# A change to a kernel

A Trainium2 kernel in Tile for eight cores. Each change is traced through the code before it is run; then its result is given, and at the end why.

## The inputs

From the reference program:

~~~python
kernel_name = 'mk_macaron_d1_jaxref_r8_b293f8'
~~~

The reference program's inputs, by name, type and shape, before any split over the cores:

~~~text
L0_attn_x: bfloat16 [2, 2048, 128]
L0_attn_rope_cos: bfloat16 [508, 4]
L0_attn_rope_sin: bfloat16 [508, 4]
L0_attn_wq: bfloat16 [128, 128]
L0_attn_wk: bfloat16 [128, 128]
L0_attn_wv: bfloat16 [128, 128]
L0_attn_wo: bfloat16 [128, 128]
L0_attn_q_norm_w: bfloat16 [8]
L0_attn_k_norm_w: bfloat16 [8]
L0_ffn_gate_w: bfloat16 [8, 128]
L0_ffn_w_gate: bfloat16 [8, 128, 176]
L0_ffn_w_up: bfloat16 [8, 128, 176]
L0_ffn_w_down: bfloat16 [8, 176, 128]
L0_ffn_sw_gate: bfloat16 [128, 176]
L0_ffn_sw_up: bfloat16 [128, 176]
L0_ffn_sw_down: bfloat16 [176, 128]
L0_ffn_shared_gate_w: bfloat16 [1, 128]
~~~

## The kernel

This version passes the check below.

~~~python
import math
import numpy as np
import ml_dtypes
import concourse.tile as tile
import concourse.bass as bass
from concourse import mybir
A = mybir.ActivationFunctionType
O = mybir.AluOpType
AX = mybir.AxisListType
BF = mybir.dt.bfloat16
F16 = mybir.dt.float16
F32 = mybir.dt.float32
I32 = mybir.dt.int32
GROUPS = [list(range(8))]
NCH = 13
SHIFT = 50.0
BG = 1.8
def input_shard_spec():
    return {}
def _selector():
    s = np.zeros((9, NCH * 128), np.float32)
    for i in range(1584):
        s[i // 176, i] = 1.0
    return s.astype(ml_dtypes.bfloat16)
def _rope_pad():
    t = np.zeros((64, 8), np.float32)
    t[:, 0:4] = 1.0
    return t.astype(ml_dtypes.bfloat16)
class Kern:
    def __init__(self, tc, ins, outs, cp, wp, pp):
        self.tc, self.nc, self.ins, self.out = tc, tc.nc, ins, outs[0]
        self.cp, self.wp, self.pp = cp, wp, pp
    def ps(self, tag, shape, dt, name):
        return self.pp.tile(shape, dt, name=name, tag=tag, bufs=3 if tag == "S" else 1)
    def identity(self):
        nc, cp = self.nc, self.cp
        ones = self.ones = cp.tile([128, 128], F32, name="ones")
        nc.gpsimd.memset(ones[:], 1.0)
        self.mhalf = cp.tile([128, 64], F32, name="mhalf")
        nc.gpsimd.memset(self.mhalf[:], -0.5)
        warm = cp.tile([128, 1], F32, name="warm")
        nc.scalar.activation(warm[:], ones[:, 0:1], A.Silu)
        self.id32 = cp.tile([128, 128], F32, name="id32")
        nc.gpsimd.affine_select(out=self.id32[:], in_=ones[:], compare_op=O.is_equal, fill=0.0, base=0,
                                pattern=[[-1, 128]], channel_multiplier=1)
        self.id16 = cp.tile([128, 128], F16, name="id16")
        nc.gpsimd.tensor_copy(self.id16[:], self.id32[:])
        self.idb = cp.tile([128, 128], BF, name="idb")
        nc.gpsimd.tensor_copy(self.idb[:], self.id32[:])
    def consts(self):
        nc, cp, ins = self.nc, self.cp, self.ins
        with self.tc.high_priority():
            self.identity()
        self.x0 = []
        warm = self.pewarm = cp.tile([128, 512], BF, name="pe_warm")
        nc.vector.memset(warm[:], 0.0)
        pw = self.ps("S", [128, 2, 512], F32, "pe_warm_out")
        for _ in range(16):
            nc.tensor.matmul(pw[:, 0, :], warm[:, 0:128], warm[:], start=True, stop=True)
        pid = nc.sync.partition_id()
        for h in range(2):
            xb = cp.tile([128, 2, 128], BF, name=f"xb{h}")
            x = ins["L0_attn_x"]
            nc.sync.dma_start(out=xb[0:64, 0, :], in_=x[h, bass.ds(pid * 64, 64), :])
            nc.sync.dma_start(out=xb[64:128, 0, :], in_=x[h, bass.ds(pid * 64 + 1536, 64), :])
            nc.sync.dma_start(out=xb[:, 1, :], in_=x[h, bass.ds(pid * 128 + 512, 128), :])
            self.x0.append(xb)
        gw = self.gw = cp.tile([9, 128], BF, name="gw")
        nc.scalar.dma_start(out=gw[0:8, :], in_=ins["L0_ffn_gate_w"][:, :])
        nc.scalar.dma_start(out=gw[8:9, :], in_=ins["L0_ffn_shared_gate_w"][:, :])
        self.wg = cp.tile([128, NCH * 128], BF, name="wg")
        self.wu = cp.tile([128, NCH * 128], BF, name="wu")
        for w, a, b in ((self.wg, "L0_ffn_w_gate", "L0_ffn_sw_gate"), (self.wu, "L0_ffn_w_up", "L0_ffn_sw_up")):
            eng = nc.scalar if w is self.wg else nc.sync
            eng.dma_start(out=w[:, 0:1408].rearrange("p (e i) -> p e i", e=8), in_=ins[a].rearrange("e h i -> h e i"))
            eng.dma_start(out=w[:, 1408:1584], in_=ins[b][:, :])
        self.sel = cp.tile([128, NCH * 128], BF, name="sel")
        nc.vector.memset(self.sel[:], 0.0)
        selt = self.nc.inline_tensor(_selector(), name="selt")
        nc.gpsimd.dma_start(out=self.sel[0:9, :], in_=selt[:, :])
        self.wd = cp.tile([128, NCH, 128], BF, name="wd")
        nc.sync.dma_start(out=self.wd[:, 0:11, :], in_=ins["L0_ffn_w_down"].rearrange("e i h -> (e i) h").rearrange("(c p) h -> p c h", p=128))
        nc.scalar.dma_start(out=self.wd[:, 11, :], in_=ins["L0_ffn_sw_down"][0:128, :])
        nc.scalar.dma_start(out=self.wd[0:48, 12, :], in_=ins["L0_ffn_sw_down"][128:176, :])
        wraw = self.wraw = cp.tile([128, 4, 128], BF, name="wraw")
        for i, n in enumerate(("wq", "wk", "wv", "wo")):
            (nc.sync if i % 2 else nc.scalar).dma_start(out=wraw[:, i, :], in_=ins["L0_attn_" + n][:, :])
        nw = cp.tile([128, 2, 8], BF, name="nw")
        for i, n in enumerate(("q_norm_w", "k_norm_w")):
            nc.gpsimd.dma_start(out=nw[:, i, :], in_=ins["L0_attn_" + n][:].unsqueeze(0).broadcast_to([128, 8]))
        dram = self.nc.dram_tensor("rope_tab", [512, 8], BF)
        padt = self.nc.inline_tensor(_rope_pad(), name="rope_pad")
        nc.gpsimd.dma_start(out=dram[0:4, :], in_=padt[0:4, :])
        nc.gpsimd.dma_start(out=dram[4:512, 0:4], in_=ins["L0_attn_rope_cos"][:, :])
        nc.gpsimd.dma_start(out=dram[4:512, 4:8], in_=ins["L0_attn_rope_sin"][:, :])
        pidg = nc.gpsimd.partition_id()
        rb = cp.tile([128, 8], BF, name="rb")
        nc.gpsimd.dma_start(out=rb[0:64, :], in_=padt[:, :])
        nc.gpsimd.dma_start(out=rb[64:128, :], in_=dram[bass.ds(pidg * 64, 64), :])
        self.cos = cp.tile([128, 8], F32, name="cos")
        self.sin = cp.tile([128, 8], F32, name="sin")
        c4 = self.cos[:].rearrange("p (d two) -> p d two", two=2)
        s4 = self.sin[:].rearrange("p (d two) -> p d two", two=2)
        for i in range(2):
            nc.gpsimd.tensor_copy(c4[:, :, i], rb[:, 0:4])
        nc.gpsimd.tensor_scalar(s4[:, :, 0], rb[:, 4:8], -1.0, None, op0=O.mult)
        nc.gpsimd.tensor_copy(s4[:, :, 1], rb[:, 4:8])
        self.wqk = cp.tile([128, 2, 16, 8], F32, name="wqk")
        nc.gpsimd.tensor_scalar(self.wqk[:, 0], nw[:, 0:1, :].broadcast_to([128, 16, 8]), 1.0 / math.sqrt(8.0), None, op0=O.mult)
        nc.gpsimd.tensor_copy(self.wqk[:, 1], nw[:, 1:2, :].broadcast_to([128, 16, 8]))
        self.wcos = cp.tile([128, 2, 16, 8], F32, name="wcos")
        self.wsin = cp.tile([128, 2, 16, 8], F32, name="wsin")
        for a in range(2):
            nc.gpsimd.tensor_tensor(self.wcos[:, a], self.wqk[:, a], self.cos[:].unsqueeze(1).broadcast_to([128, 16, 8]), op=O.mult)
            for i in range(2):
                nc.gpsimd.tensor_tensor(self.wsin[:, a, :, i::2], self.wqk[:, a, :, 1 - i::2], self.sin[:, i::2].unsqueeze(1).broadcast_to([128, 16, 4]), op=O.mult)
        self.qtok, self.ktok, self.vown, self.kall, self.vall, self.kown = [], [], [], [], [], []
        for h in range(2):
            q = cp.tile([128, 2, 4, 4, 32], F16, name=f"qtok{h}")
            k = cp.tile([128, 2, 2, 4, 32], F16, name=f"ktok{h}")
            v = cp.tile([128, 2, 16, 9], F16, name=f"vown{h}")
            nc.gpsimd.memset(q[:], 0.0)
            nc.gpsimd.memset(k[:], 0.0)
            nc.gpsimd.memset(k[:, :, :, :, 16], 1.0)
            nc.gpsimd.memset(v[:, :, :, 8], 1.0)
            self.qtok.append(q)
            self.ktok.append(k)
            self.vown.append(v)
            self.kown.append(cp.tile([128, 2, 256], F16, name=f"kown{h}"))
            self.kall.append(cp.tile([128, 8, 2, 256], F16, name=f"kall{h}"))
            self.vall.append(cp.tile([128, 8, 2 * 16 * 9], F16, name=f"vall{h}"))
        self.cTs = [cp.tile([128, 256], F16, name=f"cT{i}") for i in range(2)]
        self.qz = [cp.tile([128, 4, 4, 64], F16, name=f"qz{i}") for i in range(2)]
        for z in self.cTs + self.qz:
            nc.gpsimd.memset(z[:], 0.0)
        self.nc_ = 0
        self.hold = self.tail = False
        self.gwT = None
    def prep_gate(self):
        nc, cp, gw = self.nc, self.cp, self.gw
        pt = self.ps("pv", [128, 9], BF, "pt_gw")
        nc.tensor.transpose(pt[:], gw[:], self.idb[0:9, 0:9])
        self.gwT = cp.tile([128, 9], BF, name="gwT")
        nc.vector.tensor_copy(self.gwT[:, 0:8], pt[:, 0:8])
        nc.vector.tensor_scalar(self.gwT[:, 8:9], pt[:, 8:9], 0.5, None, op0=O.mult)
    def prep_weights(self):
        nc, cp, wraw = self.nc, self.cp, self.wraw
        pw = self.ps("pv", [128, 4, 128], BF, "pt_w")
        for i in range(4):
            nc.tensor.transpose(pw[:, i, :], wraw[:, i, :], self.idb[:])
        self.wqkvo = cp.tile([128, 512], BF, name="wqkvo")
        nc.vector.tensor_copy(self.wqkvo[:], pw[:].rearrange("p a b -> p (a b)"))
    def rsqrt(self, x, scale, eps, n, pre, power=False, pool=True):
        nc, wp = self.nc, self.wp
        v = wp.tile([128, n], F32, name=pre + "_rv", tag=f"rs_v{n}", bufs=2)
        nc.vector.tensor_scalar(v[:], x, scale, eps, op0=O.mult, op1=O.add)
        y = wp.tile([128, n], F32, name=pre + "_rs", tag=f"rs_y{n}", bufs=2)
        if power:
            nc.gpsimd.tensor_tensor(y[:], v[:], self.mhalf[:, 0:n], op=O.pow)
            return y
        sh = wp.tile([128, n], I32, name=pre + "_sh", tag=f"rs_sh{n}", bufs=2)
        nc.vector.tensor_scalar(sh[:], v[:].bitcast(I32), 1, None, op0=O.logical_shift_right)
        nc.vector.tensor_scalar(y[:].bitcast(I32), sh[:], -1.0, float(0x5F3759DF), op0=O.mult, op1=O.add)
        t = wp.tile([128, n], F32, name=pre + "_t", tag=f"rs_t{n}", bufs=2)
        if n > 2 and pool:
            g = nc.gpsimd
            for _ in range(2):
                g.tensor_tensor(t[:], y[:], y[:], op=O.mult)
                g.tensor_tensor(t[:], t[:], v[:], op=O.mult)
                g.tensor_scalar(t[:], t[:], -0.5, 1.5, op0=O.mult, op1=O.add)
                g.tensor_tensor(y[:], y[:], t[:], op=O.mult)
            return y
        for _ in range(2):
            nc.vector.tensor_tensor(t[:], y[:], y[:], op=O.mult)
            nc.vector.scalar_tensor_tensor(t[:], v[:], -0.5, t[:], op0=O.mult, op1=O.mult)
            nc.vector.scalar_tensor_tensor(y[:], t[:], 1.5, y[:], op0=O.add, op1=O.mult)
        return y
    def ln_steps(self, x, pre, split, res):
        nc, wp = self.nc, self.wp
        g = nc.gpsimd
        st = wp.tile([128, 2, 6], F32, name=pre + "_st", tag="ln_st", bufs=2)
        mv = wp.tile([128, 2, 2], F32, name=pre + "_mv", tag="ln_mv", bufs=2)
        for j in range(2):
            nc.vector.bn_stats(st[:, j, :], x[:, j, :])
        yield 0.5
        for j in range(2):
            nc.vector.bn_aggr(mv[:, j, :], st[:, j, :])
        rs = self.rsqrt(mv[:, :, 1], 1.0, 1e-5, 2, pre, True)
        yield 1.0
        hi = wp.tile([128, 2, 128], F16, name=pre + "_hi", tag="ln_hi", bufs=2)
        if not split:
            for j in range(2):
                nc.vector.tensor_scalar(hi[:, j, :], x[:, j, :], mv[:, j, 0:1], rs[:, j:j + 1], op0=O.subtract, op1=O.mult)
            res.append((hi, None))
            yield 0.5
            return
        xn = wp.tile([128, 2, 128], F32, name=pre + "_xn", tag="ln_xn", bufs=2)
        for j in range(2):
            nc.vector.tensor_scalar(xn[:, j, :], x[:, j, :], mv[:, j, 0:1], rs[:, j:j + 1], op0=O.subtract, op1=O.mult)
        yield 0.5
        nc.vector.tensor_copy(hi[:], xn[:])
        lo = wp.tile([128, 2, 128], F16, name=pre + "_lo", tag="ln_lo", bufs=2)
        g.tensor_tensor(lo[:], xn[:], hi[:], op=O.subtract)
        res.append((hi, lo))
        yield 1.0
    def gating(self, lg, pre, bg, tag="m"):
        nc, wp = self.nc, self.wp
        e = nc.gpsimd if bg else nc.vector
        t8 = wp.tile([128, 2, 8], F32, name=pre + "_t8", tag="f_t8", bufs=2)
        for j in range(2):
            nc.vector.max(t8[:, j, :], lg[:, j, 0:8])
        yield 0.4
        nb = wp.tile([128, 2], F32, name=pre + "_nb", tag="f_nb", bufs=2)
        e.tensor_tensor(nb[:], t8[:, :, 0], t8[:, :, 1], op=O.add)
        e.tensor_scalar(nb[:], nb[:], -0.5, None, op0=O.mult)
        e.memset(t8[:, :, 2:8], 3.0e38)
        yield 0.7 * bg
        rp = wp.tile([128, 2, 8], F32, name=pre + "_rp", tag="f_rp", bufs=2)
        for j in range(2):
            nc.vector.match_replace(rp[:, j, :], t8[:, j, :], lg[:, j, 0:8], -3.0e38)
        mk = wp.tile([128, 2, 9], F32, name=pre + "_mk", tag="f_mk", bufs=2)
        e.memset(mk[:], 1.0)
        nc.vector.tensor_tensor(mk[:, :, 0:8], rp[:], lg[:, :, 0:8], op=O.not_equal)
        th = wp.tile([128, 2, 9], F32, name=pre + "_th", tag="f_th", bufs=2)
        for j in range(2):
            nc.scalar.activation(th[:, j, 0:8], lg[:, j, 0:8], A.Tanh, bias=nb[:, j:j + 1], scale=1.0)
        nc.scalar.activation(th[:, :, 8], lg[:, :, 8], A.Tanh)
        yield 2.0 * bg
        yield 2.0 * bg
        c = wp.tile([128, 2, 9], F16, name=pre + "_c", tag="f_c", bufs=2)
        nc.vector.scalar_tensor_tensor(c[:], th[:], 1.0, mk[:], op0=O.add, op1=O.mult)
        yield 0.5
        pc = self.ps(tag, [9, 256], F16, pre + "_pc")
        for j in range(2):
            nc.tensor.transpose(pc[:, j * 128:(j + 1) * 128], c[:, j, :], self.id16[:])
        self.cT = self.cTs[self.nc_ % 2]
        self.nc_ += 1
        nc.vector.tensor_copy(self.cT[0:9, :], pc[:])
        yield 0.5
    def spread(self, cT, pre):
        nc = self.nc
        d = nc.dram_tensor(pre + "_cd", [9, 256], F16)
        nc.sync.dma_start(out=d[:, :], in_=cT[0:9, :])
        cb = self.cp.tile([128, NCH, 256], F16, name=pre + "_cb")
        for e in range(9):
            a, end = 176 * e, 176 * e + 176
            while a < end:
                n = min(end, (a // 128 + 1) * 128) - a
                nc.sync.dma_start(out=cb[a % 128:a % 128 + n, a // 128, :], in_=d[e:e + 1, :].broadcast_to([n, 256]))
                a += n
        return cb
    def ffn_bg(self, x, y, pre):
        bg = True
        nc, wp = self.nc, self.wp
        res = []
        yield from self.ln_steps(x, pre, True, res)
        hi, lo = res[0]
        pt = self.ps("m", [128, 4, 128], F16, pre + "_pt")
        for j in range(2):
            nc.tensor.transpose(pt[:, j, :], hi[:, j, :], self.id16[:])
        xT = wp.tile([128, 4, 128], F16, name=pre + "_xT", tag="f_xT", bufs=2)
        for j in range(2):
            nc.tensor.transpose(pt[:, 2 + j, :], lo[:, j, :], self.id16[:])
        nc.vector.tensor_copy(xT[:], pt[:])
        xhT = xT[:, 0:2, :].rearrange("p a b -> p (a b)")
        yield 0.4
        pl = self.ps("m", [128, 2, 16], F32, pre + "_pl")
        for j in range(2):
            nc.tensor.matmul(pl[:, j, 0:9], xT[:, j, :], self.gwT[:], start=True, stop=False)
            nc.tensor.matmul(pl[:, j, 0:9], xT[:, 2 + j, :], self.gwT[:], start=False, stop=True)
        lg = wp.tile([128, 2, 9], F32, name=pre + "_lg", tag="f_lg", bufs=2)
        nc.vector.tensor_copy(lg[:], pl[:, :, 0:9])
        yield 0.3
        yield from self.gating(lg, pre, bg)
        cT = self.cT
        hh = wp.tile([128, NCH, 256], F16, name=pre + "_h", tag="f_h", bufs=2)
        cb = self.spread(cT, pre)
        for c0 in range(0, NCH, 2):
            n = min(2, NCH - c0)
            rows = 128 if n == 2 else 48
            def mm(w, rhs, name):
                if self.tail:
                    p = self.ps("S", [128, 2, 512], F32, f"{pre}_{name}{c0}")[:, 0, :]
                    for i in range(n):
                        cc = c0 + i
                        nc.tensor.matmul(p[0:rows, i * 256:(i + 1) * 256], w[:, cc * 128:cc * 128 + rows], rhs, start=True, stop=True)
                    return p[0:rows, 0:n * 256]
                p = self.ps("m", [128, 512], F32, f"{pre}_{name}{c0}")
                for i in (*range(n), 0):
                    cc = c0 + i
                    nc.tensor.matmul(p[0:rows, i * 256:(i + 1) * 256], w[:, cc * 128:cc * 128 + rows], rhs, start=True, stop=True)
                return p[0:rows, 0:n * 256]
            def tl(name):
                return wp.tile([128, 512], F16, name=f"{pre}_{name}{c0}", tag="f_" + name, bufs=2)[0:rows, 0:n * 256]
            hv = hh[0:rows, c0:c0 + n, :].rearrange("p a b -> p (a b)")
            sg = tl("sgb")
            G = mm(self.wg, xhT, "g")
            if self.tail:
                nc.scalar.activation(sg, G, A.Silu)
                yield 0
                U = mm(self.wu, xhT, "u")
                nc.vector.tensor_tensor(hv, U, sg, op=O.mult)
                yield 0
                continue
            th = tl("th")
            nc.scalar.activation(th, G, A.Tanh, scale=0.5)
            nc.vector.scalar_tensor_tensor(sg, th, 1.0, G, op0=O.add, op1=O.mult)
            yield 1.6
            U = mm(self.wu, xhT, "u")
            nc.vector.scalar_tensor_tensor(hv, U, 0.5, sg, op0=O.mult, op1=O.mult)
            yield 1.5
        for c0 in range(0, NCH, 4):
            m = min(4, NCH - c0)
            rows = 128 if m == 4 else 48
            hv = hh[0:rows, c0:c0 + m, :]
            nc.vector.tensor_tensor(hv, hv, cb[0:rows, c0:c0 + m, :], op=O.mult)
            yield 0.3
        po = self.ps("pv" if self.tail else "m", [128, 2, 128], F32, pre + "_po")
        self.hold = True
        for j in range(2):
            for cc in range(NCH):
                rows = 128 if cc < 12 else 48
                nc.tensor.matmul(po[:, j, :], hh[0:rows, cc, j * 128:(j + 1) * 128], self.wd[0:rows, cc, :], start=(cc == 0), stop=(cc == NCH - 1))
                if cc in (4, 9) or (cc == NCH - 1 and not j):
                    yield 0.5 * bg
        nc.vector.scalar_tensor_tensor(y, po[:], 0.25, x[:], op0=O.mult, op1=O.add)
        self.hold = False
        yield 0.4
    def ffn_fg(self, x, y, pre, power=True, late=False):
        nc, wp, V = self.nc, self.wp, self.nc.vector
        st = wp.tile([128, 2, 6], F32, name=pre + "_st", tag="ln_st", bufs=2)
        mv = wp.tile([128, 2, 2], F32, name=pre + "_mv", tag="ln_mv", bufs=2)
        for j in range(2):
            V.bn_stats(st[:, j, :], x[:, j, :])
        for j in range(2):
            V.bn_aggr(mv[:, j, :], st[:, j, :])
        rs = self.rsqrt(mv[:, :, 1], 1.0, 1e-5, 2, pre, power)
        yield
        if self.gwT is None:
            self.prep_gate()
        hi = wp.tile([128, 2, 128], F16, name=pre + "_hi", tag="ln_hi", bufs=2)
        for j in range(2):
            V.tensor_scalar(hi[:, j, :], x[:, j, :], mv[:, j, 0:1], rs[:, j:j + 1], op0=O.subtract, op1=O.mult)
        yield
        pt = self.ps("S" if late else "m", [128, 4, 128], F16, pre + "_pt")
        xT = wp.tile([128, 4, 128], F16, name=pre + "_xT", tag="f_xT", bufs=2)
        for j in range(2):
            nc.tensor.transpose(pt[:, j, :], hi[:, j, :], self.id16[:])
        V.tensor_copy(xT[:, 0:2], pt[:, 0:2])
        xhT = xT[:, 0:2, :].rearrange("p a b -> p (a b)")
        hh = wp.tile([128, NCH, 256], F16, name=pre + "_h", tag="f_h", bufs=2)
        G, S, C = {}, {}, {}
        def span(p):
            n = 2 if p < 6 else 1
            return 2 * p, n, 128 if n == 2 else 48
        def issue(p):
            c0, n, rows = span(p)
            gu = G[p] = self.ps("S", [128, 2, 512], F32, f"{pre}_gu{p}")
            for a, w in ((0, self.wg), (1, self.wu)):
                for i in range(n):
                    cc = c0 + i
                    nc.tensor.matmul(gu[0:rows, a, i * 256:(i + 1) * 256], w[:, cc * 128:cc * 128 + rows], xhT, start=True, stop=True)
            S[p] = wp.tile([128, 512], F16, name=f"{pre}_sg{p}", tag="f_sg", bufs=4)
            nc.scalar.activation(S[p][0:rows, 0:n * 256], gu[0:rows, 0, 0:n * 256], A.Silu)
        def mult(p):
            c0, n, rows = span(p)
            hv = hh[0:rows, c0:c0 + n, :].rearrange("p a b -> p (a b)")
            V.tensor_tensor(hv, G[p][0:rows, 1, 0:n * 256], S[p][0:rows, 0:n * 256], op=O.mult)
        def spread(c0):
            m = min(4, NCH - c0)
            rows = 128 if m == 4 else 48
            cs = wp.tile([128, 4, 256], F16, name=f"{pre}_cs{c0}", tag="f_cs", bufs=2)
            CB = self.ps("S", [128, 2, 512], F32, f"{pre}_cb{c0}")
            cv = CB[:].rearrange("p a b -> p (a b)")
            for i in range(m):
                cc = c0 + i
                nc.tensor.matmul(cv[0:rows, i * 256:(i + 1) * 256], self.sel[:, cc * 128:cc * 128 + rows], self.cT[:], start=True, stop=True)
            C[c0] = cs[0:rows, 0:m].rearrange("p a b -> p (a b)")
            nc.scalar.copy(C[c0], cv[0:rows, 0:m * 256])
        def weigh(c0):
            m = min(4, NCH - c0)
            rows = 128 if m == 4 else 48
            hv = hh[0:rows, c0:c0 + m, :].rearrange("p a b -> p (a b)")
            V.tensor_tensor(hv, hv, C[c0], op=O.mult)
        def down(c0):
            for j in range(2):
                for cc in range(c0, min(c0 + 4, NCH)):
                    rows = 128 if cc < 12 else 48
                    nc.tensor.matmul(po[j][:, 0:128], hh[0:rows, cc, j * 128:(j + 1) * 128], self.wd[0:rows, cc, :], start=(cc == 0), stop=(cc == NCH - 1))
        def low():
            xn = wp.tile([128, 2, 128], F32, name=pre + "_xn", tag="ln_xn", bufs=2)
            for j in range(2):
                V.tensor_scalar(xn[:, j, :], x[:, j, :], mv[:, j, 0:1], rs[:, j:j + 1], op0=O.subtract, op1=O.mult)
            lo = wp.tile([128, 2, 128], F16, name=pre + "_lo", tag="ln_lo", bufs=2)
            V.tensor_tensor(lo[:], xn[:], hi[:], op=O.subtract)
            return lo
        def logits(lo, pt):
            for j in range(2):
                nc.tensor.transpose(pt[:, 2 + j, :], lo[:, j, :], self.id16[:])
            V.tensor_copy(xT[:, 2:4], pt[:, 2:4])
            pl = self.ps("m", [128, 2, 16], F32, pre + "_pl")
            for j in range(2):
                nc.tensor.matmul(pl[:, j, 0:9], xT[:, j, :], self.gwT[:], start=True, stop=False)
                nc.tensor.matmul(pl[:, j, 0:9], xT[:, 2 + j, :], self.gwT[:], start=False, stop=True)
            lg = wp.tile([128, 2, 9], F32, name=pre + "_lg", tag="f_lg", bufs=2)
            return lg, pl
        def rest():
            lo = low()
            yield 1.2
            lg, pl = logits(lo, self.ps("m", [128, 4, 128], F16, pre + "_pt2"))
            yield 0.7
            V.tensor_copy(lg[:], pl[:, :, 0:9])
            yield 0.3
            yield from self.gating(lg, pre, True)
            C["cb"] = self.spread(self.cT, pre)
        def rest2():
            cb = C["cb"]
            for c0 in range(0, NCH, 4):
                m = min(4, NCH - c0)
                rows = 128 if m == 4 else 48
                hv = hh[0:rows, c0:c0 + m, :]
                V.tensor_tensor(hv, hv, cb[0:rows, c0:c0 + m, :], op=O.mult)
                yield 0.4
            po = self.ps("m", [128, 2, 128], F32, pre + "_po")
            self.hold = True
            for j in range(2):
                for cc in range(NCH):
                    rows = 128 if cc < 12 else 48
                    nc.tensor.matmul(po[:, j, :], hh[0:rows, cc, j * 128:(j + 1) * 128], self.wd[0:rows, cc, :], start=(cc == 0), stop=(cc == NCH - 1))
                    if cc in (4, 9) or (cc == NCH - 1 and not j):
                        yield 0.5
            V.scalar_tensor_tensor(y[:], po[:], 0.25, x[:], op0=O.mult, op1=O.add)
            self.hold = False
            yield 0.4
        yield
        if late:
            self.rest, self.rest2 = rest, rest2
            for p in range(3):
                issue(p)
                yield
            for p in range(7):
                mult(p)
                if p < 4:
                    issue(p + 3)
                yield
            return
        for p in range(3):
            issue(p)
        lo = low()
        mult(0)
        lg, pl = logits(lo, pt)
        mult(1)
        issue(3)
        V.tensor_copy(lg[:], pl[:, :, 0:9])
        yield
        g = self.gating(lg, pre, False)
        next(g)
        mult(2)
        issue(4)
        next(g)
        next(g)
        mult(3)
        issue(5)
        next(g)
        yield
        mult(4)
        next(g)
        run(g)
        spread(0)
        mult(5)
        issue(6)
        yield
        po = [self.ps(t, [128, 512], F32, f"{pre}_po{t}") for t in ("m", "pv")]
        weigh(0)
        spread(4)
        mult(6)
        down(0)
        weigh(4)
        yield
        spread(8)
        down(4)
        spread(12)
        weigh(8)
        down(8)
        weigh(12)
        yield
        down(12)
        for j in range(2):
            V.scalar_tensor_tensor(y[:, j], po[j][:, 0:128], 0.25, x[:, j, :], op0=O.mult, op1=O.add)
        yield
    def qkv(self, x, h, bg):
        nc, wp, e = self.nc, self.wp, self.nc.vector
        pre = f"a{h}"
        if bg:
            res = []
            yield from self.ln_steps(x, pre, False, res)
            hi = res[0][0]
        else:
            st = wp.tile([128, 2, 6], F32, name=pre + "_st", tag="ln_st", bufs=2)
            mv = wp.tile([128, 2, 2], F32, name=pre + "_mv", tag="ln_mv", bufs=2)
            for j in range(2):
                e.bn_stats(st[:, j, :], x[:, j, :])
            for j in range(2):
                e.bn_aggr(mv[:, j, :], st[:, j, :])
            rs = self.rsqrt(mv[:, :, 1], 1.0, 1e-5, 2, pre, True)
            yield
            hi = wp.tile([128, 2, 128], F16, name=pre + "_hi", tag="ln_hi", bufs=2)
            for j in range(2):
                e.tensor_scalar(hi[:, j, :], x[:, j, :], mv[:, j, 0:1], rs[:, j:j + 1], op0=O.subtract, op1=O.mult)
        pt = self.ps("m", [128, 2, 128], F16, pre + "_pt")
        for j in range(2):
            nc.tensor.transpose(pt[:, j, :], hi[:, j, :], self.id16[:])
        xT = wp.tile([128, 2, 128], F16, name=pre + "_xT", tag="a_xT", bufs=2)
        nc.vector.tensor_copy(xT[:], pt[:])
        yield 0.7
        raw = wp.tile([128, 2, 384], F32, name=pre + "_raw", tag="a_raw", bufs=1)
        sq = wp.tile([128, 2, 256], F32, name=pre + "_sq", tag="a_sq", bufs=1)
        if bg:
            for j in range(2):
                p = self.ps("m", [128, 512], F32, f"{pre}_qkv{j}")
                nc.tensor.matmul(p[:, 0:384], xT[:, j, :], self.wqkvo[:, 0:384], start=True, stop=True)
                nc.vector.tensor_copy(raw[:, j], p[:, 0:384])
                yield 1.2
            nc.gpsimd.tensor_copy(self.vown[h][:, :, :, 0:8], raw[:, :, 256:384].rearrange("p j (h d) -> p j h d", d=8))
            nc.vector.tensor_tensor(sq[:], raw[:, :, 0:256], raw[:, :, 0:256], op=O.mult)
            yield 0.6
        else:
            ps = [self.ps("m", [128, 512], F32, pre + "_qkv0"), self.ps("pv", [128, 512], F32, pre + "_qkv1")]
            for j in range(2):
                nc.tensor.matmul(ps[j][:, 0:384], xT[:, j, :], self.wqkvo[:, 0:384], start=True, stop=True)
            for j in range(2):
                nc.scalar.activation(sq[:, j, :], ps[j][:, 0:256], A.Square)
            for j in range(2):
                nc.scalar.copy(raw[:, j, 0:256], ps[j][:, 0:256])
            for j in range(2):
                nc.scalar.copy(self.vown[h][:, j, :, 0:8], ps[j][:, 256:384].rearrange("p (h d) -> p h d", d=8))
            yield
        v5 = "p (t g s) d -> p t g (s d)"
        ss = wp.tile([128, 2, 2, 16], F32, name=pre + "_ss", tag="a_ss", bufs=2)
        for a in range(2):
            nc.vector.tensor_reduce(ss[:, a], sq[:, :, 128 * a:128 * a + 128].rearrange("p j (h d) -> p j h d", d=8), axis=AX.X, op=O.add)
        rs2 = self.rsqrt(ss[:].rearrange("p a j h -> p (a j h)"), 0.125, 1e-6, 64, pre, False, bg)
        for _ in range(3 if bg else 1):
            yield 1.6
        for a in (1, 0):
            p = f"{pre}{a}"
            rs = rs2[:, 32 * a:32 * a + 32]
            qn = wp.tile([128, 32, 8], F32, name=p + "_qn", tag="a_qn", bufs=2)
            src = raw[:, :, 128 * a:128 * a + 128].rearrange("p j (h d) -> p j h d", d=8)
            e.tensor_tensor(qn[:].rearrange("p (j h) d -> p j h d", j=2), src, rs.rearrange("p (j h) -> p j h", j=2).unsqueeze(3).broadcast_to([128, 2, 16, 8]), op=O.mult)
            t1 = wp.tile([128, 16, 8], F32, name=p + "_t1", tag="a_t1", bufs=2)
            t2 = wp.tile([128, 16, 8], F32, name=p + "_t2", tag="a_t2", bufs=2)
            e.tensor_tensor(t1[:], qn[:, 0:16], self.wcos[:, a], op=O.mult)
            for i in range(2):
                e.tensor_tensor(t2[:, :, i::2], qn[:, 0:16, 1 - i::2], self.wsin[:, a, :, i::2], op=O.mult)
            t1v, t2v = t1[:].rearrange(v5, t=2, g=4), t2[:].rearrange(v5, t=2, g=4)
            if a:
                e.tensor_tensor(self.ktok[h][:, 0, :, :, 0:16], t1v, t2v, op=O.add)
                e.tensor_tensor(self.ktok[h][:, 1, :, :, 0:16], qn[:, 16:32].rearrange(v5, t=2, g=4), self.wqk[:, 1].rearrange(v5, t=2, g=4), op=O.mult)
                pk = self.ps("m", [128, 2, 256], F16, pre + "_pk")
                for t in range(2):
                    for j in range(2):
                        nc.tensor.transpose(pk[:, t, j * 128:(j + 1) * 128], self.ktok[h][:, j, t].rearrange("p g c -> p (g c)"), self.id16[:])
                nc.vector.tensor_copy(self.kown[h][:], pk[:])
                self.exchange(h)
            else:
                w = self.wqk[:, 0].rearrange(v5, t=2, g=4)
                q1 = qn[:, 16:32].rearrange(v5, t=2, g=4)
                for hg in range(4):
                    t, s = divmod(hg, 2)
                    sl = slice(8 * s, 8 * s + 8)
                    e.tensor_tensor(self.qtok[h][:, 0, hg, :, sl], t1v[:, t, :, sl], t2v[:, t, :, sl], op=O.add)
                    nc.gpsimd.tensor_tensor(self.qtok[h][:, 1, hg, :, sl], q1[:, t, :, sl], w[:, t, :, sl], op=O.mult)
            yield 1.2
        yield 1.6
    def qT(self, h, hg, name, pool, tag):
        nc = self.nc
        pq = self.ps("m", [128, 256], F16, f"{name}_pq")
        for j in range(2):
            nc.tensor.transpose(pq[:, j * 128:(j + 1) * 128], self.qtok[h][:, j, hg].rearrange("p g c -> p (g c)"), self.id16[:])
        t = pool.tile([128, 256], F16, name=name, tag=tag, bufs=8)
        nc.vector.tensor_copy(t[:], pq[:])
        return t
    def exchange(self, h):
        with self.tc.collective(replica_groups=GROUPS, shared_outs=[self.kall[h][:], self.vall[h][:]], sems=2) as cc:
            sk, sv = cc.sems
            n = cc.remote_dma_broadcast_einops(self.kall[h][:].rearrange("p r t k -> p r (t k)"), self.kown[h][:].rearrange("p t k -> p (t k)"), remote_sem=sk, repeat="R p f -> S p R f")
            m = cc.remote_dma_broadcast_einops(self.vall[h][:], self.vown[h][:].rearrange("p j h d -> p (j h d)"), remote_sem=sv, repeat="R p f -> S p R f")
            cc.wait_inc(sk, n, acquire=[self.kall[h][:]])
            cc.wait_inc(sv, m, acquire=[self.vall[h][:]])
    def max_hg(self, h, hg):
        nc = self.nc
        t = hg // 2
        first = not (h or hg)
        qz = self.qz[self.nz % 2]
        self.nz += 1
        if first:
            q0 = self.ps("m", [128, 256], F16, f"q0{h}{hg}_pq")
            for j in range(2):
                nc.tensor.transpose(q0[:, j * 128:(j + 1) * 128], self.qtok[h][:, j, hg].rearrange("p g c -> p (g c)"), self.id16[:])
        else:
            q0 = self.qT(h, hg, f"q0{h}{hg}", self.wp, "q0")
        for g in range(4):
            sl = slice(32 * g, 32 * g + 32)
            cp = (nc.scalar.copy if g % 2 else nc.vector.tensor_copy) if first else nc.gpsimd.tensor_copy
            cp(qz[sl, :, g, :], q0[sl, :].rearrange("p (k c) -> p k c", k=4))
        yield 1.2
        m8 = self.wp.tile([128, 4, 2], F32, name=f"m8{h}{hg}", tag="m8", bufs=3)
        blk = lambda k, p: qz[:, k, 2 * p:2 * p + 2, :].rearrange("p a b -> p (a b)")
        pm = None
        for p in range(2):
            if first:
                pm = pm or self.ps("S", [128, 2, 512], F32, f"pm{h}{hg}")
                o = pm[:, p, :]
            else:
                o = self.ps("m", [128, 512], F32, f"pm{h}{hg}{p}")[:]
            nc.tensor.matmul(o, blk(1, p), self.kall[h][:, :, t, 64:128], start=True, stop=True)
            if not first:
                nc.tensor.matmul(o, blk(1, p), self.kall[h][:, :, t, 64:128], start=True, stop=True)
            nc.vector.reduce_max(m8[:, 0, p:p + 1], o, axis=AX.X)
            if not first:
                yield 1.5
        if first:
            pn = self.ps("S", [128, 2, 512], F32, f"pn{h}{hg}")[:, 0, 0:384].rearrange("p (a b) -> p a b", a=6)
        else:
            pn = self.ps("m", [128, 6, 64], F32, f"pn{h}{hg}")[:]
        ks = self.kall[h][:, 0, t, 64:128]
        for i, k in enumerate((3, 0, 2)):
            for p in range(2):
                nc.tensor.matmul(pn[:, 2 * i + p, :], blk(k, p), ks, start=True, stop=True)
        nc.vector.tensor_reduce(m8[:, 1:4].rearrange("p a b -> p (a b)"), pn, axis=AX.X, op=O.max)
        yield 1.2
        e = nc.vector if first else nc.gpsimd
        q = self.qtok[h]
        for u in range(2):
            for half in range(2):
                e.tensor_scalar(q[64 * half:64 * half + 64, :, hg, u::2, 16], m8[64 * u:64 * u + 64, 2 - 2 * half:4 - 2 * half, :],
                                -1.0, -SHIFT, op0=O.mult, op1=O.add)
        if not first:
            yield 1.6
        self.qt[h, hg] = self.qT(h, hg, f"qT{h}{hg}", self.wp, "qT")
        yield 0.35
    def finish_hg(self, h, hg):
        nc, wp = self.nc, self.wp
        t, s = divmod(hg, 2)
        ot = wp.tile([128, 256], F32, name=f"ot{h}{hg}", tag="t_ot", bufs=2)
        nc.vector.tensor_copy(ot[:], self.pv[:])
        yield 0.35
        pot = self.ps("m", [128, 2, 4, 32], F32, f"pot{h}{hg}")
        for j in range(2):
            nc.tensor.transpose(pot[:, j].rearrange("p g c -> p (g c)"), ot[:, j * 128:(j + 1) * 128], self.id32[:])
        rl = self.rl[:, h, hg]
        nc.vector.reciprocal(rl, pot[:, :, :, 8])
        nc.vector.tensor_tensor(self.at[h][:, :, t, :, s, :], pot[:, :, :, 0:8], rl.unsqueeze(3).broadcast_to([128, 2, 4, 8]), op=O.mult)
        yield 0.5
    def project(self, h):
        nc, wp = self.nc, self.wp
        pa = self.ps("m", [128, 2, 128], F16, f"pa{h}")
        for j in range(2):
            nc.tensor.transpose(pa[:, j, :], self.at[h][:, j].rearrange("p t g s d -> p (t g s d)"), self.id16[:])
        aT = wp.tile([128, 2, 128], F16, name=f"aT{h}", tag="t_aT", bufs=2)
        nc.vector.tensor_copy(aT[:], pa[:])
        yield 0.4
        pw = self.ps("m", [128, 2, 128], F32, f"pw{h}")
        for j in range(2):
            nc.tensor.matmul(pw[:, j, :], aT[:, j, :], self.wqkvo[:, 384:512], start=True, stop=True)
        nc.vector.tensor_tensor(self.x2[h][:], pw[:], self.x1[h][:], op=O.add)
        yield 0.4
    def scores(self, h, hg, r):
        nc = self.nc
        t = hg // 2
        qT = self.qt[h, hg]
        S = [self.ps("S", [128, 2, 512], F32, f"S{h}{hg}{r}{sp}") for sp in range(2)]
        for j in range(2):
            for g in range(4):
                nc.tensor.matmul(S[g // 2][:, g % 2, j * 256:(j + 1) * 256], self.kall[h][32 * g:32 * g + 32, r, t, j * 128:(j + 1) * 128],
                                 qT[32 * g:32 * g + 32, :], start=True, stop=True, tile_position=(32 * g, 0))
        return S
    def exps(self, h, hg, r, S):
        P = []
        for sp in range(2):
            p = self.wp.tile([128, 2, 512], BF, name=f"P{h}{hg}{r}{sp}", tag="P", bufs=6)
            self.nc.scalar.activation(p[:], S[sp][:], A.Exp)
            P.append(p)
        return P
    def values(self, h, hg, r, P):
        t, s = divmod(hg, 2)
        v = self.vall[h][:, r, :].rearrange("p (j h d) -> p j h d", j=2, d=9)
        for j in range(2):
            for g in range(4):
                self.nc.tensor.matmul(self.pv[32 * g:32 * g + 9, :], v[:, j, 8 * t + 2 * g + s, :], P[g // 2][:, g % 2, j * 256:(j + 1) * 256],
                                      start=(r == 0 and j == 0), stop=(r == 7 and j == 1), tile_position=(0, 32 * g))
    def attention(self, bg):
        seq = [(h, hg, r) for h in range(2) for hg in range(4) for r in range(8)]
        S = self.scores(*seq[0])
        prev, left = None, 0.0
        for i, (h, hg, r) in enumerate(seq):
            left = min(left + BG, BG)
            P = self.exps(h, hg, r, S)
            if i + 1 < len(seq):
                n = seq[i + 1]
                while (n[0], n[1]) not in self.qt:
                    next(bg)
                S = self.scores(*n)
            fin = prev is not None and prev[2] == 7
            if left > 0 and not fin:
                left -= next(bg, 9.0)
            if prev is not None:
                self.values(*prev)
                if fin:
                    while self.hold:
                        next(bg)
                    run(self.finish_hg(prev[0], prev[1]))
                    self.finished.add(prev[0:2])
                    left = 0.0
            prev = (h, hg, r, P)
            while left >= 0.6:
                left -= next(bg, 9.0)
        self.values(*prev)
        while self.hold:
            next(bg)
        run(self.finish_hg(1, 3))
    def attention_exact(self, h):
        nc, wp = self.nc, self.wp
        for hg in range(4):
            nc.vector.memset(self.qtok[h][:, :, hg, :, 16], 0.0)
            q0 = self.qT(h, hg, f"qX{h}{hg}", wp, "q0")
            em = wp.tile([128, 2, 2, 4], F32, name=f"em{h}{hg}", tag="em", bufs=2)
            for g in range(4):
                for j in range(2):
                    for p in range(2):
                        pm = self.ps("S", [128, 2, 512], F32, f"em{h}{hg}{g}{j}{p}")
                        for i in range(2):
                            r0 = 4 * p + 2 * i
                            nc.tensor.matmul(pm[:, i, :], q0[32 * g:32 * g + 32, 128 * j:128 * j + 128],
                                             self.kall[h][32 * g:32 * g + 32, r0:r0 + 2, hg // 2, :], start=True, stop=True, tile_position=(32 * g, 0))
                        nc.vector.reduce_max(em[:, p, j, g:g + 1], pm[:].rearrange("p a b -> p (a b)"), axis=AX.X)
            nc.vector.tensor_tensor(em[:, 0], em[:, 0], em[:, 1], op=O.max)
            nc.vector.tensor_scalar(self.qtok[h][:, :, hg, :, 16], em[:, 0], -1.0, None, op0=O.mult)
            self.qt[h, hg] = self.qT(h, hg, f"qE{h}{hg}", self.wp, "qT")
            for r in range(8):
                self.values(h, hg, r, self.exps(h, hg, r, self.scores(h, hg, r)))
            for _ in self.finish_hg(h, hg):
                pass
    def check(self):
        nc, cp = self.nc, self.cp
        rl = self.rl[:].rearrange("p a b c d -> p (a b c d)")
        ok = cp.tile([128, 64], F32, name="ok")
        nc.vector.tensor_scalar(ok[:], rl, 1.0e-36, None, op0=O.is_ge)
        nc.vector.scalar_tensor_tensor(ok[:], rl, 1.0e25, ok[:], op0=O.is_le, op1=O.mult)
        cnt = cp.tile([128, 1], F32, name="okc")
        nc.vector.reduce_sum(cnt[:], ok[:], axis=AX.X)
        pc = self.ps("m", [1, 1], F32, "okp")
        nc.tensor.matmul(pc[:], cnt[:], self.ones[:, 0:1], start=True, stop=True)
        bad = cp.tile([1, 1], I32, name="bad")
        nc.vector.tensor_scalar(bad[:], pc[:], -1.0, 8192.0, op0=O.mult, op1=O.add)
        return nc.values_load(bad[0:1, 0:1], min_val=0, max_val=8192)
    def chain(self, *gens):
        for g in gens:
            yield from g
    def output(self):
        nc = self.nc
        ya = self.cp.tile([128, 8, 512], BF, name="yall")
        with self.tc.collective(replica_groups=GROUPS, shared_outs=[ya[:]], sems=1) as cc:
            (s,) = cc.sems
            n = cc.remote_dma_broadcast_einops(ya[:], self.y[:].rearrange("p h j c -> p (h j c)"), remote_sem=s, repeat="R p f -> S p R f")
            cc.wait_inc(s, n, acquire=[ya[:]])
        yv = ya[:].rearrange("p r (h j c) -> p r h j c", h=2, j=2)
        for h in range(2):
            o = self.out[h]
            (nc.sync, nc.scalar)[h].dma_start(out=o[512:1536].rearrange("(r p) c -> p r c", p=128), in_=yv[:, :, h, 1, :])
            (nc.scalar, nc.sync)[h].dma_start(out=o[0:512].rearrange("(r p) c -> p r c", p=64), in_=yv[0:64, :, h, 0, :])
            nc.gpsimd.dma_start(out=o[1536:2048].rearrange("(r p) c -> p r c", p=64), in_=yv[64:128, :, h, 0, :])
def run(g):
    for _ in g:
        pass
def kernel(tc, ins, outs):
    with tc.sbuf_pool(name="cp", bufs=1) as cp, tc.sbuf_pool(name="wp", bufs=2) as wp, tc.psum_pool(name="pp", bufs=1) as pp:
        k = Kern(tc, ins, outs, cp, wp, pp)
        k.qt, k.nz, k.finished = {}, 0, set()
        k.at = [cp.tile([128, 2, 2, 4, 2, 8], F16, name=f"at{h}") for h in range(2)]
        k.x1 = [cp.tile([128, 2, 128], F32, name=f"x1{h}") for h in range(2)]
        k.x2 = [cp.tile([128, 2, 128], F32, name=f"x2{h}") for h in range(2)]
        k.y = cp.tile([128, 2, 2, 128], BF, name="yb")
        k.rl = cp.tile([128, 2, 4, 2, 4], F32, name="rl")
        k.consts()
        E = mybir.EngineType
        def work():
            yield from k.max_hg(0, 1)
            yield from k.rest()
            yield from k.max_hg(0, 2)
            yield from k.rest2()
            yield from k.qkv(k.x1[1], 1, True)
            yield from k.max_hg(0, 3)
            for hg in range(4):
                yield from k.max_hg(1, hg)
            while (0, 3) not in k.finished:
                yield 9.0
            yield from k.project(0)
            yield from k.ffn_bg(k.x2[0], k.y[:, 0], "f20")
        def adv(g, n=1):
            for _ in range(n):
                next(g, None)
        nc = tc.nc
        bg = work()
        with tc.manual_schedule(engines={E.PE, E.Activation, E.DVE}):
            run(k.ffn_fg(k.x0[0], k.x1[0], "f10", False))
            qa = k.qkv(k.x1[0], 0, False)
            fb = k.ffn_fg(k.x0[1], k.x1[1], "f11", True, True)
            adv(qa)
            k.prep_weights()
            adv(fb)
            adv(qa)
            adv(fb)
            adv(qa)
            adv(fb, 4)
            adv(qa)
            adv(qa)
            run(qa)
            gm = k.max_hg(0, 0)
            adv(gm)
            run(fb)
            ex = wp.tile([128, 1], F32, name="exp_set")
            nc.scalar.activation(ex[:], k.id32[:, 0:1], A.Exp)
            run(gm)
            k.pv = k.ps("pv", [128, 256], F32, "pv")
            nc.vector.memset(k.pv[:], 0.0)
            k.attention(bg)
            k.tail = True
            run(k.project(1))
            ft = k.ffn_fg(k.x2[1], k.y[:, 1], "f21")
            for _ in range(5):
                adv(ft)
                adv(bg, 2)
            run(bg)
            bad = k.check()
            run(ft)
        with tc.If(bad != 0):
            for h in range(2):
                k.pv = k.ps("pv", [128, 256], F32, f"pvx{h}")
                nc.vector.memset(k.pv[:], 0.0)
                k.attention_exact(h)
                run(k.project(h))
                run(k.ffn_fg(k.x2[h], k.y[:, h], f"g2{h}"))
        k.output()
~~~

## The check

Each version is built for the chip and then run in the instruction-level simulator with its race detector on. The run must end, and the outputs must be finite and agree with the reference within bounds. A version can fail by a data race, a semaphore race, a deadlock, NaN or inf, wrong values, a read of memory that it has not written, or a refusal by the build. The simulator fills memory that was never written with NaN and refuses most reads of bytes that still belong to an earlier tile. Tile gives a tile its slot at its first write; tiles of one tag take their slots in the order in which the code first writes them, while other ready work may be reordered; a deadlock over slots is found when the kernel is built.

## Change 1, to the kernel above

~~~diff
--- before.py
+++ after.py
@@ -785,19 +785,32 @@
         k.rl = cp.tile([128, 2, 4, 2, 4], F32, name="rl")
         k.consts()
         E = mybir.EngineType
-        def work():
-            yield from k.max_hg(0, 1)
+        def merge(first, second):
+            gens = [first, second]
+            while gens:
+                g = gens[0]
+                c = next(g, None)
+                if c is None:
+                    gens.remove(g)
+                    continue
+                yield c
+                if not k.hold:
+                    gens.reverse()
+        def batch1():
             yield from k.rest()
-            yield from k.max_hg(0, 2)
             yield from k.rest2()
             yield from k.qkv(k.x1[1], 1, True)
-            yield from k.max_hg(0, 3)
-            for hg in range(4):
-                yield from k.max_hg(1, hg)
+        def maxes(h, hgs):
+            for hg in hgs:
+                yield from k.max_hg(h, hg)
+        def batch0():
             while (0, 3) not in k.finished:
-                yield 9.0
+                yield 0.7
             yield from k.project(0)
             yield from k.ffn_bg(k.x2[0], k.y[:, 0], "f20")
+        def work():
+            yield from merge(maxes(0, (1, 2, 3)), batch1())
+            yield from merge(maxes(1, range(4)), batch0())
         def adv(g, n=1):
             for _ in range(n):
                 next(g, None)
~~~

### Trace

1. Diff, one hunk. `work()` loses its straight list of generators. New `merge(first, second)` steps two generators alternately, reversing `gens` after each yield unless `k.hold` is set. New `batch1()` holds `rest`, `rest2` and `qkv(x1[1], 1, True)`. New `maxes(h, hgs)` chains `max_hg`. New `batch0()` holds the wait on `(0, 3) in k.finished` (each turn now 0.7, not 9.0), `project(0)` and `ffn_bg`. `work()` becomes `merge(maxes(0, (1,2,3)), batch1())`, then `merge(maxes(1, range(4)), batch0())`. No shape or index changes. Issue order changes for tags `m` (one PSUM slot), `q0`, `qT`, `m8`, `f_*`, `ln_*` and `a_*`.

2. Names and yield values. `k.rest` and `k.rest2` are set by `fb` in its `late` branch, before `k.attention(bg)` first resumes `bg`; generator bodies run lazily, so the names exist. `merge` treats `None` as exhaustion. Could a live generator yield `None`? The bare `yield` lines in `qkv` sit under `else` of `if bg`, and here `bg` is True. `rest`, `rest2`, `max_hg`, `project` and `ffn_bg` yield numbers, and the tail's `yield 0` is not `None`. Nothing is dropped.

3. Tag `m`. `ps` gives `bufs=3 if tag == "S" else 1`, so all `m` tiles share one slot. A new `m` tile's first write waits for the release of the previous one, and that release depends on every accessor of the previous one. PE, Activation and DVE run under `tc.manual_schedule(...)`, so on those three the order printed by the generators is the queue order. For tag `m`, interleaving is therefore safe if no generator leaves an `m` tile unread at a yield where `merge` can reverse. The merge guards only with `k.hold`. Which yields leave one open?

4. `max_hg`, not first. `qT` allocates `pq`, transposes, copies on DVE, all before any yield. Each `pm{h}{hg}{p}` gets two matmuls and `reduce_max` before `yield 1.5`. `pn` is reduced before `yield 1.2`. No `m` tile stays open at a yield of this generator.

5. `rest2`. `po` stays open across yields, but `self.hold = True` is set before the first of these and cleared after the final `scalar_tensor_tensor`. With hold set, `if not k.hold: gens.reverse()` leaves the same generator in front. Closed by that line. The same pair of assignments protects `po` in `ffn_bg`.

6. `qkv` with bg. `pt` is copied to `xT` before `yield 0.7`. Each `_qkv{j}` is copied to `raw` before `yield 1.2`. `_pk` is copied to `kown` before the exchange. Nothing open.

7. `gating`. `_pc` is transposed and copied into `self.cT` without a yield between. `ffn_bg`: `_pt` copied before `yield 0.4`, `_pl` copied before `yield 0.3`, and `G` and `U` are each consumed before their yields. `project`: `pa` and `pw` are each consumed before theirs. All closed.

8. `rest` remains:
`lg, pl = logits(lo, self.ps("m", ... "_pt2"))`
`yield 0.7`
`V.tensor_copy(lg[:], pl[:, :, 0:9])`
`logits` allocates `pl = self.ps("m", [128, 2, 16], F32, ...)`, writes it with four matmuls and returns without reading it. The only read comes after `yield 0.7`. `self.hold` is False here. So this tile is open at a yield where `merge` reverses.

9. Run the merge by hand from its start, with `gens = [maxes, batch1]` and hold False:
 - next 1: `max_hg(0,1)`: `q00 1` transposes, copies, yields 1.2. Reverse.
 - next 2: `rest`: `low()`, yields 1.2. Reverse.
 - next 3: `max_hg(0,1)`, p=0: `pm010` in `m`, `reduce_max`, yields 1.5. Reverse.
 - next 4: `rest`: `_pt2` in `m`, copied to `xT[:, 2:4]`; then `pl` in `m`, matmuls, yields 0.7. `pl` unread. Reverse.
 - next 5: `max_hg(0,1)`, p=1: `pm011` in `m`, two matmuls on PE, `reduce_max` on DVE, yields 1.5. Reverse.
 - next 6: `rest`: `tensor_copy(lg, pl)` on DVE.

10. Waits at next 5. The PE matmul into `pm011` is its first write and needs the slot held by `pl`. The release of `pl` waits for `tensor_copy(lg, pl)`. That copy is on DVE behind `reduce_max(m8[:, 0, 1:2], pm011)`. That `reduce_max` waits for the PE matmul. Cycle: PE matmul, release of `pl`, DVE copy, DVE reduce, PE matmul.

11. Could something break the cycle? Reordering the copy ahead would, but DVE is in the manually scheduled set. Could `attention` insert calls that change the order? It uses the same `bg` everywhere, so each `next(bg)` takes the next step in the sequence of step 9; it only adds `exps`, `scores`, `values` and `finish_hg` between steps. A `finish_hg` there would ask for another `m` tile (`pot`) and not read `pl`. Nothing reads `pl` earlier.

12. Did the version before have the same opening? There `rest` resumed directly after its own `yield 0.7`, since `yield from k.rest()` kept it alone in `work()`. Only a `finish_hg` could land between, and the first is due after r=7 of hg 0, a position set by the budget. The interleaving makes a foreign `m` tile there certain.

13. Remaining places. `batch0` waiting: `yield 0.7` lets `left -= ...` end within a few turns, and `(0, 3)` is added to `finished` by `attention` itself. When `maxes` has ended and `batch0` waits alone, `while (n[0], n[1]) not in self.qt` is already satisfied, as `qt` is then full. While both live, that loop alternates and still advances `maxes`. No Python endless loop. Exchange of half 1 precedes `maxes(1, ...)`, since the first merge drains both generators.

14. Weighing: names, yield values, `hold` and the exchange order close. The `pl` tile in `rest` is open over a yield where the merge switches to `pm011` in the same single slot, with PE and DVE order fixed. This holds on every schedule and is found while slots are assigned at build. The forecast is a deadlock.

Verdict before the run: it deadlocks (chance of passing: 4 in 100).

### Result

The version deadlocked.

~~~text
concourse.bass_interp.DeadlockException: Deadlock detected!
Tile pm011_709 (needed by I-710, InstMatmult from kernel.py::617) is waiting for a slot of tag 'm' of pool 'pp' (bufs=1); all of that tag's slots are held by f11_pl_695.
If the tiles on a line above must be live at the same time, raise bufs= for their tag or give some of them another tag.
Core 0, ins I-711, InstMatmult from kernel.py::619 deadlocked waiting for instruction I-710, InstMatmult from kernel.py::617 to start in instruction I-711
Core 0, ins I-712, InstTensorReduce from kernel.py::620 deadlocked waiting for instruction I-711, InstMatmult from kernel.py::619 to complete in instruction I-712
Core 0, ins I-719, InstMatmult from kernel.py::676 deadlocked waiting for instruction I-711, InstMatmult from kernel.py::619 to start in instruction I-719
Core 0, ins I-720, InstMatmult from kernel.py::676 deadlocked waiting for instruction I-719, InstMatmult from kernel.py::676 to start in instruction I-720
Core 0, ins I-721, InstMatmult from kernel.py::676 deadlocked waiting for instruction I-720, InstMatmult from kernel.py::676 to start in instruction I-721
Core 0, ins I-723, InstMatmult from kernel.py::676 deadlocked waiting for instruction I-722, InstMatmult from kernels/ti
~~~

## Trying a fix

Step 8 names the open tile and steps 9 and 10 give the cycle. The message agrees: `pm011_709`, needed by I-710, waits for tag 'm' (bufs=1), held by `f11_pl_695`, while I-712, the `InstTensorReduce`, waits for I-711. `rest` must read `pl` before it yields.

~~~diff
--- before.py
+++ after.py
@@ -409,6 +409,6 @@
             yield 1.2
             lg, pl = logits(lo, self.ps("m", [128, 4, 128], F16, pre + "_pt2"))
+            V.tensor_copy(lg[:], pl[:, :, 0:9])
             yield 0.7
-            V.tensor_copy(lg[:], pl[:, :, 0:9])
             yield 0.3
             yield from self.gating(lg, pre, True)
~~~

The last access of `pl` now precedes both yields, so `pm011` finds its slot released. Yield values stay. The other `m` tiles close before a switch or sit under `hold`. The risk is the tail: `ffn_fg` leaves `f21_pt` open in `m` while `adv(bg, 2)` runs. Roughly 12 units of work should remain then, against 25.8 after gating, where the tail path of `ffn_bg` takes `S` and `pv`. A pass is likely. Chance of passing: 87 in 100.

The patched version passed the check.

The run confirms that `pl`, read before its first yield, no longer blocks `pm011`, and that nothing the deadlock hid fails the check; the patched version was not run on a chip. The patch cures the fault and keeps the whole merge. It gives up the 0.7 step between the logits matmuls and their copy. Setting `self.hold` across that yield would be another way, which was not run. The 12 units stay an estimate.

## Why change 1 failed

The deciding rule comes from `ps`, where tag `m` has one slot: a new tile of the tag waits until every accessor of the previous one is done, and on engines with a fixed order the freeing read must not be queued behind the newcomer's own work. Before the change, `yield from k.rest()` resumed the same generator after its `yield 0.7`, so no `max_hg` could come between.

On a chip. The build stops while the instructions are being ordered, so no program exists and nothing reaches a chip.

The trace in hindsight. Steps 8 to 10 decided it and hold. Step 12 rightly found why the passing kernel escaped. The failing run did not test the clearances of the other `m` tiles in steps 4 to 7, nor the exchange order in step 13. The patched version keeps the same merge and the same 0.7 in `batch0`, and it passed, so in the simulator they hold there.

To carry over. When generators that once ran one after another are interleaved over a single-slot PSUM tag with fixed engine order, list each yield where a tile of that tag has been written and still has an access to come, a read or a further write. At each of them, let nothing that runs before the last access take the tag, as a hold flag ensures, or move the last access before the yield, or raise `bufs=` for the tag or give one of the tiles another tag.
